# A change to a kernel

A Trainium2 kernel in raw Bass. Each change is traced through the code before it is run; then its result is given, and at the end why.

## The inputs

From the reference program:

~~~python
kernel_name = 'mk_seq_postln_d1_jaxref_r8_8e675a'
~~~

The reference program's inputs, by name, type and shape:

~~~text
L0_attn_x: float32 [4, 512, 256]
L0_attn_Wq: float32 [256, 256]
L0_attn_bq: float32 [256]
L0_attn_Wk: float32 [256, 256]
L0_attn_bk: float32 [256]
L0_attn_Wv: float32 [256, 256]
L0_attn_bv: float32 [256]
L0_attn_Wo: float32 [256, 256]
L0_attn_bo: float32 [256]
L0_ffn_w_gate: float32 [256, 8]
L0_ffn_w_gate_up: float32 [8, 256, 256]
L0_ffn_w_down: float32 [8, 128, 256]
L0_ffn_w_sh_gate_up: float32 [256, 1024]
L0_ffn_w_sh_down: float32 [512, 256]
~~~

## The kernel

This version passes the check below. Parts that the changes do not touch are left out, as marked.

~~~python
from contextlib import ExitStack
import numpy as np
import concourse.bass as bass
from concourse import mybir
F32 = mybir.dt.float32
F32R = mybir.dt.float32r
BF16 = mybir.dt.bfloat16
I32 = mybir.dt.int32
U32 = mybir.dt.uint32
ALU = mybir.AluOpType
ACT = mybir.ActivationFunctionType
AX = mybir.AxisListType
P = 128
NB, SEQ, D = 4, 512, 256
KD = D // P
NH, DH = 16, 16
HB = P // DH
NE, TOPK, IM, IS = 8, 2, 128, 512
CS = IS // P
TB = SEQ // P
T = NB * TB
TOK = NB * SEQ
NT = -(-((TOK * TOPK + NE * (P - 1)) // P) // 4) * 4
NSLOT = NT * P
EPS_ATT, EPS_LN = 1e-6, 1e-5
AW = KD * 2 * D + KD * D + KD * D
WKV, WQ, WO = 0, KD * 2 * D, KD * 2 * D + KD * D
SH_GU = 0
SH_DN = SH_GU + KD * 2 * IS
EX = SH_DN + CS * D
EX_W = KD * 2 * IM + D
FW = EX + NE * EX_W
CHUNK = 512
NCH = FW // CHUNK
RING = 4
WORDS = NT // RING + 1
WORD_TILES = RING + 2
NTW = (WORDS + 1) * RING
E_BITS = (NE - 1).bit_length()
C_ID, C_BLK = 0, P
C_HEAD = C_BLK + P
C_DEC = C_HEAD + HB
C_EPS = C_DEC + TB
C_IOTA = C_EPS + TB
C_TRI = C_IOTA + NE
C_TILE = C_TRI + P
NC_ = C_TILE + NTW
RSQRT_MAGIC = 0x5F3759DF
def build(nc, xT, x, watt, batt, bq, wffn, wgate, consts, out):
    x_scat = nc.dram_tensor("x_slots", [NSLOT, D], F32).ap()
    y_scat = nc.dram_tensor("y_slots", [NSLOT, D], F32).ap()
    ctx = ExitStack()
    with ctx:
        def sb(name, shape, dt=F32):
            return ctx.enter_context(nc.sbuf_tensor(name, shape, dt))
        def sem(name):
            return ctx.enter_context(nc.semaphore(name))
        cst = sb("cst", [P, NC_])
        tri = sb("tri", [P, P], BF16)
        ones = sb("ones", [P, P], BF16)
# ... lines 61 to 68 left out
        stage = sb("stage", [P, 2, CHUNK])
        xt_raw = sb("xt_raw", [P, 2, KD, SEQ])
        xt_hi = sb("xt_hi", [P, 2, KD, SEQ], F32R)
        xt_lo = sb("xt_lo", [P, 2, KD, SEQ], F32R)
        x1 = sb("x1", [P, T, D])
        wa_raw = x1[:, T // 2:, :].rearrange("p t d -> p (t d)")
        k_sb = sb("k_sb", [P, TB, D])
        v_sb = sb("v_sb", [P, TB, KD, P + 1])
        q_t = sb("q_t", [P, KD, SEQ])
        kvm = sb("kvm", [P, KD, P + HB])
        z = sb("z", [P, 2, KD, HB])
        o_sb = sb("o_sb", [P, TB, D])
        ot_hi = sb("ot_hi", [P, KD, SEQ], F32R)
        ot_lo = sb("ot_lo", [P, KD, SEQ], F32R)
        x1_t = sb("x1_t", [P, KD, SEQ])
        x1t_hi = sb("x1t_hi", [P, NB, KD, SEQ], F32R)
        x1t_lo = sb("x1t_lo", [P, NB, KD, SEQ], F32R)
        stat = sb("stat", [P, TB, 6])
        mv = sb("mv", [P, TB, 2])
        nw = sb("nw", [P, 5, TB])
        nwi = sb("nwi", [P, TB], I32)
        logit = sb("logit", [P, T, NE])
        top_v = sb("top_v", [P, T, 8])
        top_i = sb("top_i", [P, T, 8], U32)
        ix_f = sb("ix_f", [P, T, TOPK])
# ... lines 94 to 97 left out
        slot = sb("slot", [P, TOPK, T], U32)
        w_top = sb("w_top", [P, TOPK, T])
        wtmp = sb("wtmp", [P, 3, T])
        cnt = sb("cnt", [P, 6, NE])
        cnt_i = sb("cnt_i", [P, 2, NE], I32)
        te_c = sb("te_c", [1, NTW, NE])
        te_f = sb("te_f", [1, NTW])
        te_w = sb("te_w", [1, WORDS])
        te_i = sb("te_i", [1, WORDS], I32)
        b_raw = k_sb[0:33, 0:3, :].rearrange("p a d -> p (a d)")
        stage_zero = x1t_hi[:, NB - 1, :, :].rearrange("p k n -> p (k n)").bitcast(F32)
        sg, hf = xt_raw[:, 0], xt_raw[:, 1]
        hh_hi = xt_hi[:, :, :, :].rearrange("p a k n -> p (a k) n")
        hh_lo = xt_lo[:, :, :, :].rearrange("p a k n -> p (a k) n")
        xg = o_sb
        ey = x1_t[:, :, :].rearrange("p k (a n) -> p (k a) n", a=2)
        xe_hi, xe_lo = (o[:, 0, :].rearrange("p (a k n) -> p a k n", a=2, k=KD) for o in (ot_hi, ot_lo))
        he_hi, he_lo = (o[:, 1, 0:2 * IM].rearrange("p (a n) -> p a n", a=2) for o in (ot_hi, ot_lo))
        eg = q_t[:, 0, 0:2 * IM].rearrange("p (a n) -> p a n", a=2)
        eh = q_t[:, 1, 0:2 * IM].rearrange("p (a n) -> p a n", a=2)
        g_1 = k_sb
        g_2 = v_sb[:, :, :, :].rearrange("p t k n -> p (t k n)")[:, 0:TB * D].rearrange(
            "p (t d) -> p t d", t=TB)
        ident = cst[:, C_ID:C_ID + P]
        blk = cst[:, C_BLK:C_BLK + P]
        headm = cst[:, C_HEAD:C_HEAD + HB]
        bank = [ctx.enter_context(nc.psum_tensor(f"bank{i}", [P, 512], F32)) for i in range(8)]
        names = """b_cleared cst_in bias_in small_in watt_in0 watt_in1 watt_in2 res_in0 res_in1 res_in2 res_in3
# ... lines 126 to 129 left out
            hot_out rank_mm slots_out exp_in exp_out te_out scattered0 scattered1 scattered2 scattered3
            sgu_mm sg_out sh_out shh_out shl_out sdn_mm sres_out
            xt_e_mm xe_hi_out xe_lo_out egu_mm eg_out eh_out eht_mm he_hi_out he_lo_out ey_mm ey_out
            gath0 gath1 gath2 gath3 acc_out ln_out fin_out stored
            dve_chain pool_chain act_chain tail_norm""".split()
        S = {n: sem(n) for n in names}
        xg_in = [sem(f"xg_in{u}") for u in range(RING)]
        ey_st = [sem(f"ey_st{u}") for u in range(RING)]
        gath = [S[f"gath{u}"] for u in range(TB)]
        xt_in = [S["xt_in0"], S["xt_in1"]]
        stage_in = [S["stage_in0"], S["stage_in1"]]
        block = ctx.enter_context(nc.Block())
        @block.sync
        def _(sp):
            def load_xt(b):
                sp.dma_start(xt_raw[:, b % 2], xT[b].rearrange("p (k n) -> p k n", k=KD)).then_inc(xt_in[b % 2], 16)
            def load_res(b):
                sp.dma_start(x1[:, b * TB:(b + 1) * TB, :], x[b].rearrange("(t p) d -> p t d", p=P)
                             ).then_inc(S[f"res_in{b}"], 16)
            load_xt(0)
            sp.dma_start(wa_raw[:, WKV:WQ], watt[:, WKV:WQ]).then_inc(S["watt_in0"], 16)
            sp.dma_start(wa_raw[:, WQ:WO], watt[:, WQ:WO]).then_inc(S["watt_in1"], 16)
            load_xt(1)
            sp.dma_start(wa_raw[:, WO:AW], watt[:, WO:AW]).then_inc(S["watt_in2"], 16)
            load_res(0)
            load_res(1)
            def load_chunk(i):
                if i >= 2:
                    sp.wait_ge(S["wf_split"], 2 * (i - 1))
                sp.dma_start(stage[:, i % 2, :], wffn[:, i * CHUNK:(i + 1) * CHUNK]).then_inc(stage_in[i % 2], 16)
            for i in range(NCH):
                if i == 6:
                    sp.wait_ge(S["ow_split"], 2)
                    load_res(2)
                    load_res(3)
                if i in (5, 8):
                    b = 2 if i == 5 else 3
                    sp.wait_ge(S["xhi_ready"], b - 1)
                    sp.wait_ge(S["xlo_ready"], b - 1)
                    load_xt(b)
                load_chunk(i)
            for b in range(NB):
                sp.wait_ge(S[f"scattered{b}"], 16 * TOPK * TB)
            def load_tile(j, u, first=False):
                if not first:
                    sp.wait_ge(S["xt_e_mm"], j - RING + 1)
                sp.dma_start(xg[:, u, :], x_scat[bass.ds(j * P, P), :]).then_inc(xg_in[u], 16)
            def store_tile(j, u):
                sp.wait_ge(S["ey_out"], j + 1)
                sp.dma_start(y_scat[bass.ds(j * P, P), :], ey[:, u, :]).then_inc(ey_st[u], 16)
            for u in range(RING):
                load_tile(u, u, first=True)
            LAG = 3
            for u in range(LAG):
                load_tile(RING + u, u)
            with sp.Fori(0, NT // RING - 2) as i:
                for v in range(RING):
                    load_tile(i * RING + (RING + LAG + v), (LAG + v) % RING)
                    store_tile(i * RING + v, v)
            load_tile(NT - 1, RING - 1)
            for j in range(NT - 2 * RING, NT):
                store_tile(j, j % RING)
            for b in range(NB):
                sp.wait_ge(S["fin_out"], TB * (b + 1))
                sp.dma_start(out[b].rearrange("(t p) d -> p t d", p=P), x1[:, b * TB:(b + 1) * TB, :]
                             ).then_inc(S["stored"], 16)
            sp.wait_ge(S["stored"], 16 * NB)
            for u in range(RING):
                sp.wait_ge(ey_st[u], 16 * (NT // RING))
        @block.tensor
        def _(pe):
            mm = nc.tensor.matmul
# ... lines 202 to 310 left out
            def shared_gu(b, c):
                i = b * CS + c
                if c == 0:
                    pe.wait_ge(S["x1hi_out"], KD * (b + 1))
                    pe.wait_ge(S["x1lo_out"], KD * (b + 1))
                if i >= 2:
                    pe.wait_ge(S["sh_out"], i - 1)
                for g in range(2):
                    o = bank[2 * (i % 2) + g][:, :]
                    for k in range(KD):
                        w = slice(SH_GU + k * 2 * IS + g * IS + c * P, SH_GU + k * 2 * IS + g * IS + (c + 1) * P)
                        last = split3(o, wf_hi[:, w], wf_lo[:, w], x1t_hi[:, b, k, :], x1t_lo[:, b, k, :],
                                      k == 0, k == KD - 1)
                last.then_inc(S["sgu_mm"], 1)
            def shared_dn(b):
                pe.wait_ge(S["shh_out"], CS * (b + 1))
                pe.wait_ge(S["shl_out"], CS * (b + 1))
                for t in range(TB):
                    if b >= 1:
                        pe.wait_ge(S["sres_out"], TB * (b - 1) + 2 * (t // 2) + 2)
                    o = bank[5 + t // 2][:, (t % 2) * D:(t % 2 + 1) * D]
                    for c in range(CS):
                        w = slice(SH_DN + c * D, SH_DN + (c + 1) * D)
                        n = slice(t * P, (t + 1) * P)
                        last = split3(o, hh_hi[:, c, n], hh_lo[:, c, n], wf_hi[:, w], wf_lo[:, w], c == 0, c == CS - 1)
                    if t % 2:
                        last.then_inc(S["sdn_mm"], 1)
# ... lines 338 to 376 left out
            shared_dn(0)
            for c in range(1, CS):
                shared_gu(1, c)
            shared_dn(1)
            def e_transposed(j, u, rounds, first=False):
                pe.wait_ge(xg_in[u], 16 * rounds)
                if not first:
                    pe.wait_ge(S["xe_lo_out"], j - 1)
                o = bank[(4, 7)[u % 2]]
                for k in range(KD):
                    last = nc.tensor.transpose(o[:, k * P:(k + 1) * P], xg[:, u, k * P:(k + 1) * P], ident)
                last.then_inc(S["xt_e_mm"], 1)
            def weights_of(q):
                word = pe.value_load(te_i[0:1, bass.ds(q, 1)], min_val=0, max_val=(1 << (E_BITS * WORD_TILES)) - 1)
                return [((word >> (E_BITS * n)) & (NE - 1)) * EX_W + EX for n in range(WORD_TILES)]
# ... lines 392 to 402 left out
            def e_h_transposed(j, u, first=False):
                pe.wait_ge(S["eh_out"], j + 1)
                if not first:
                    pe.wait_ge(S["he_lo_out"], j - 1)
                nc.tensor.transpose(bank[2 + u % 2][:, 0:P], eh[:, u % 2, :], ident).then_inc(S["eht_mm"], 1)
            def e_down(j, u, w, first=False):
# ... lines 409 to 413 left out
                split3(bank[5 + u % 2][:, 0:D], he_hi[:, u % 2, :], he_lo[:, u % 2, :], wf_hi[:, bass.ds(at, D)],
                       wf_lo[:, bass.ds(at, D)], True, True).then_inc(S["ey_mm"], 1)
            pe.wait_ge(S["te_out"], 1)
            pe.wait_ge(S["wf_split"], 2 * NCH)
            pe.wait_ge(S["sres_out"], 2 * TB)
            pe.wait_ge(S["sh_out"], 2 * CS)
            at0, at1, at2 = weights_of(0)[RING - 1:]
            e_transposed(0, 0, 1, first=True)
            e_transposed(1, 1, 1, first=True)
# ... lines 423 to 439 left out
            for s in range(NT - 2, NT + 1):
# ... lines 441 to 443 left out
                    e_h_transposed(s, s % RING)
                e_down(s - 1, (s - 1) % RING, at[s - NT + 2])
            pe.wait_ge(S["ey_out"], NT)
            shared_gu(2, 0)
            for c in range(1, CS):
                shared_gu(2, c)
            shared_gu(3, 0)
            shared_dn(2)
            for c in range(1, CS):
                shared_gu(3, c)
            shared_dn(3)
        @block.scalar
        def _(act):
            copy, activation = nc.scalar.copy, nc.scalar.activation
            chain = [0]
            def link(ins):
                chain[0] += 1
                ins.then_inc(S["act_chain"], 1)
                act.wait_ge(S["act_chain"], chain[0])
# ... lines 463 to 493 left out
                    copy(ot_hi[:, m, :], bank[(4, 7)[m]][:, :]).then_inc(S["ot_hi_out"], 1)
            def x1f_out(b):
                act.wait_ge(S["x1t_mm"], b + 1)
                if b >= 1:
                    act.wait_ge(S["lg_mm"], b)
                    act.wait_ge(S["x1lo_out"], KD * b)
                for m in range(KD):
                    copy(x1_t[:, m, :], bank[2 + m][:, :]).then_inc(S["x1f_out"], 1)
                act.wait_ge(S["x1f_out"], KD * (b + 1))
                if b == NB - 1:
                    act.wait_ge(S["zero_in"], 16 * (NT // RING))
                for m in range(KD):
                    copy(x1t_hi[:, b, m, :], x1_t[:, m, :]).then_inc(S["x1hi_out"], 1)
            split_x_hi(0)
            act.wait_ge(S["cst_in"], 16)
            for t in range(TB):
                kv_out(0, t)
# ... lines 511 to 524 left out
            def shared_sg(b, c):
                i = b * CS + c
                act.wait_ge(S["sgu_mm"], i + 1)
                if i >= 2:
                    act.wait_ge(S["sh_out"], i - 1)
                activation(sg[:, i % 2, :], bank[2 * (i % 2)][:, :], ACT.Silu).then_inc(S["sg_out"], 1)
            def shared_hh(b, c):
                i = b * CS + c
                act.wait_ge(S["sh_out"], i + 1)
                if c == 0 and b >= 1:
                    act.wait_ge(S["sdn_mm"], 2 * b)
                copy(hh_hi[:, c, :], hf[:, i % 2, :]).then_inc(S["shh_out"], 1)
# ... lines 537 to 545 left out
            activation(wtmp[:, 1, :], wtmp[:, 0, :], ACT.Exp).then_inc(S["exp_out"], 1)
            shared_sg(0, 3)
            shared_hh(0, 3)
            for c in range(CS):
                shared_sg(1, c)
                shared_hh(1, c)
            def e_x_hi(j, u, first=False):
                act.wait_ge(S["xt_e_mm"], j + 1)
                if not first:
# ... lines 555 to 567 left out
            def e_y(j, u, rounds):
                act.wait_ge(S["ey_mm"], j + 1)
                if rounds is not None:
                    act.wait_ge(ey_st[u], 16 * rounds)
                copy(ey[:, u, :], bank[5 + u % 2][:, 0:D]).then_inc(S["ey_out"], 1)
# ... lines 573 to 605 left out
                e_y(s - 1, (s - 1) % RING, (s - 1) // RING)
            def apply_norm(b, t):
                act.wait_ge(S["ln_out"], b + 1)
                activation(x1[:, b * TB + t, :], x1[:, b * TB + t, :], ACT.Identity, scale=nw[:, 1, t:t + 1],
                           bias=nw[:, 3, t:t + 1]).then_inc(S["fin_out"], 1)
            for b in (2, 3):
                for c in range(CS):
                    shared_sg(b, c)
                    shared_hh(b, c)
                    if (b, c) == (2, CS - 1):
                        for t in range(TB):
                            apply_norm(0, t)
                    if (b, c) == (3, 1):
                        for t in range(TB):
                            apply_norm(1, t)
                    if (b, c) == (3, CS - 1):
                        for t in range(TB):
                            apply_norm(2, t)
            for t in range(TB):
                apply_norm(3, t)
        @block.vector
        def _(dve):
            v = nc.vector
            chain = [0]
            def link(ins):
                chain[0] += 1
                ins.then_inc(S["dve_chain"], 1)
                dve.wait_ge(S["dve_chain"], chain[0])
# ... lines 634 to 648 left out
            S_ = v.tensor_tensor(b_row[32:33, :], b_raw[32:33, :], b_row[32:33, :].bitcast(F32), ALU.subtract)
# ... lines 650 to 685 left out
                    dve.wait_ge(S["ot_hi_out"], KD * b + m + 1)
                    v.tensor_tensor(ot_lo[:, m, :], bank[(4, 7)[m]][:, :], ot_hi[:, m, :].bitcast(F32),
                                    ALU.subtract).then_inc(S["ot_lo_out"], 1)
            def rstd(n=TB):
                va, y, t, m = nw[:, 0, :], nw[:, 1, :], nw[:, 2, :], nw[:, 3, :]
                link(v.tensor_scalar(va, mv[:, :, 1], EPS_LN, None, ALU.add))
                link(v.tensor_scalar(nwi[:, :], va.bitcast(I32), 1, None, ALU.logical_shift_right))
                link(v.tensor_scalar(y.bitcast(I32), nwi[:, :], -1.0, float(RSQRT_MAGIC), ALU.mult, ALU.add))
                for _ in range(3):
                    link(v.scalar_tensor_tensor(t, y, -0.5, y, ALU.mult, ALU.mult))
                    link(v.tensor_tensor(t, t, va, ALU.mult))
                    link(v.scalar_tensor_tensor(y, t, 1.5, y, ALU.add, ALU.mult))
                return v.scalar_tensor_tensor(m, mv[:, :, 0], -1.0, y, ALU.mult, ALU.mult)
            def r_out(b, t):
                dve.wait_ge(S["y_mm"], TB * b + t + 1)
                if t == 0:
                    dve.wait_ge(S[f"res_in{b}"], 16)
                r = x1[:, b * TB + t, :]
                v.tensor_tensor(r, bank[5 + t % 2][:, 0:D], r, ALU.add).then_inc(S["r_out"], 1)
                dve.wait_ge(S["r_out"], TB * b + t + 1)
                link(v.bn_stats(stat[:, t, :], r))
                return v.bn_aggr(mv[:, t, :], stat[:, t, :])
            def x1_out(b):
                for t in range(TB):
                    last = r_out(b, t)
                link(last)
                link(rstd())
                for t in range(TB):
                    r = x1[:, b * TB + t, :]
                    v.tensor_scalar(r, r, nw[:, 1, t:t + 1], nw[:, 3, t:t + 1], ALU.mult, ALU.add
                                    ).then_inc(S["x1_out"], 1)
            def top_two(b):
                dve.wait_ge(S["lg_mm"], b + 1)
# ... lines 719 to 734 left out
            def shared_h(b, c):
                i = b * CS + c
                dve.wait_ge(S["sg_out"], i + 1)
                if i >= 2:
                    dve.wait_ge(S["shh_out"], i - 1)
                v.tensor_tensor(hf[:, i % 2, :], bank[2 * (i % 2) + 1][:, :], sg[:, i % 2, :], ALU.mult
                                ).then_inc(S["sh_out"], 1)
            def shared_lo(b, c):
                i = b * CS + c
                dve.wait_ge(S["shh_out"], i + 1)
                v.tensor_tensor(hh_lo[:, c, :], hf[:, i % 2, :], hh_hi[:, c, :].bitcast(F32), ALU.subtract
                                ).then_inc(S["shl_out"], 1)
            def shared_out(b):
                for t in range(TB):
                    if t % 2 == 0:
                        dve.wait_ge(S["sdn_mm"], 2 * b + t // 2 + 1)
                    r = x1[:, b * TB + t, :]
                    if b < 2 and t == 0:
                        dve.wait_ge(S[f"scattered{b}"], 16 * TOPK * TB)
                    v.tensor_tensor(r, bank[5 + t // 2][:, (t % 2) * D:(t % 2 + 1) * D], r, ALU.add
                                    ).then_inc(S["sres_out"], 1)
            def route():
                link(v.tensor_copy(ix_f[:, :, :], top_i[:, :, 0:TOPK]))
                iota = cst[:, C_IOTA:C_IOTA + NE].unsqueeze(1).broadcast_to([P, T, NE])
                for j in range(TOPK):
                    link(v.tensor_tensor(hot[:, j, :].rearrange("p (t e) -> p t e", t=T), iota,
                                         ix_f[:, :, j:j + 1].broadcast_to([P, T, NE]), ALU.is_equal))
                v.tensor_tensor(hot_m[:, :], hot[:, 0, :], hot[:, 1, :], ALU.add).then_inc(S["hot_out"], 1)
                v.tensor_tensor(wtmp[:, 0, :], top_v[:, :, 1], top_v[:, :, 0], ALU.subtract).then_inc(S["tail_norm"], 1)
            def slots():
# ... lines 765 to 776 left out
                for j in range(TOPK):
                    link(v.tensor_tensor(hot[:, j, :], hot[:, j, :], pos[:, :], ALU.mult))
                    link(v.tensor_reduce(slot_f[:, j, :], hot[:, j, :].rearrange("p (t e) -> p t e", t=T), AX.X, ALU.add))
                v.tensor_copy(slot[:, :, :], slot_f[:, :, :]).then_inc(S["slots_out"], 1)
                link(v.tensor_tensor(te_c[:, :, :], c[0:1, 2, :].unsqueeze(1).broadcast_to([1, NTW, NE]),
                                     cst[0:1, C_TILE:C_TILE + NTW].unsqueeze(2).broadcast_to([1, NTW, NE]), ALU.is_le))
                link(v.tensor_reduce(te_f[:, :], te_c[:, :, :], AX.X, ALU.add))
                link(v.tensor_scalar(te_f[:, :], te_f[:, :], float(NE - 1), None, ALU.min))
                def column(n):
                    return te_f[:, :].rearrange("p (q w) -> p q w", w=RING)[:, n // RING:n // RING + WORDS, n % RING]
                link(v.tensor_copy(te_w[:, :], column(WORD_TILES - 1)))
                for n in reversed(range(WORD_TILES - 1)):
                    dst = te_w if n else te_i
# ... lines 790 to 813 left out
            for c in range(1, CS):
                shared_h(1, c)
                shared_lo(1, c)
            shared_out(1)
            def e_x_lo(j, u, first=False):
                dve.wait_ge(S["xe_hi_out"], j + 1)
                if not first:
                    dve.wait_ge(S["egu_mm"], j - 1)
# ... lines 822 to 852 left out
            for s in (NT - 2, NT - 1):
                e_h_lo(s, s % RING)
            def combine(b, t):
                dve.wait_ge(gath[t], 32 * (b + 1))
                i = b * TB + t
                dve.wait_ge(S["sres_out"], i + 1)
                r = x1[:, i, :]
                link(v.scalar_tensor_tensor(r, g_1[:, t, :], w_top[:, 0, i:i + 1], r, ALU.mult, ALU.add))
                v.scalar_tensor_tensor(r, g_2[:, t, :], w_top[:, 1, i:i + 1], r, ALU.mult, ALU.add
                                       ).then_inc(S["acc_out"], 1)
                dve.wait_ge(S["acc_out"], i + 1)
                link(v.bn_stats(stat[:, t, :], r))
                if b >= 1 and t == 0:
                    dve.wait_ge(S["fin_out"], TB * b)
                link(v.bn_aggr(mv[:, t, :], stat[:, t, :]))
                if t == TB - 1:
                    rstd().then_inc(S["ln_out"], 1)
            for c in range(CS):
                shared_h(2, c)
                shared_lo(2, c)
                combine(0, c)
            shared_h(3, 0)
            shared_out(2)
            shared_lo(3, 0)
            combine(1, 0)
            combine(1, 1)
            shared_h(3, 1)
            shared_lo(3, 1)
            combine(1, 2)
            combine(1, 3)
            shared_h(3, 2)
            shared_lo(3, 2)
            combine(2, 0)
            combine(2, 1)
            shared_h(3, 3)
            shared_lo(3, 3)
            combine(2, 2)
            combine(2, 3)
            shared_out(3)
            for t in range(TB):
                combine(3, t)
        @block.gpsimd
        def _(pool):
            g = nc.gpsimd
            g.memset(stage_zero, 0.0).then_inc(S["pool_chain"], 1)
            pool.wait_ge(S["pool_chain"], 1)
            for j in range(0, NT, RING):
                pool.dma_start(x_scat[j * P:(j + RING) * P, :].rearrange("(a p) d -> p a d", p=P),
                               stage_zero.rearrange("p (a d) -> p a d", a=RING)).then_inc(S["zero_in"], 16)
            def split_x_lo(b):
                pool.wait_ge(S["xhi_ready"], b + 1)
                for k in range(KD):
                    last = g.tensor_tensor(xt_lo[:, b % 2, k, :], xt_raw[:, b % 2, k, :],
                                           xt_hi[:, b % 2, k, :].bitcast(F32), ALU.subtract)
                last.then_inc(S["xlo_ready"], 1)
            def split_chunk(i):
                pool.wait_ge(stage_in[i % 2], 16 * (i // 2 + 1))
                c = slice(i * CHUNK, (i + 1) * CHUNK)
                g.tensor_copy(wf_hi[:, c], stage[:, i % 2, :]).then_inc(S["wf_split"], 1)
                pool.wait_ge(S["wf_split"], 2 * i + 1)
                g.tensor_tensor(wf_lo[:, c], stage[:, i % 2, :], wf_hi[:, c].bitcast(F32), ALU.subtract
                                ).then_inc(S["wf_split"], 1)
            def x1_lo(b):
                pool.wait_ge(S["x1hi_out"], KD * (b + 1))
                for m in range(KD):
                    g.tensor_tensor(x1t_lo[:, b, m, :], x1_t[:, m, :], x1t_hi[:, b, m, :].bitcast(F32),
                                    ALU.subtract).then_inc(S["x1lo_out"], 1)
            per = -(-NCH // NB)
            split_x_lo(0)
            split_x_lo(1)
            done = 0
            for b in range(NB):
                if b >= 1:
                    x1_lo(b - 1)
                for _ in range(per):
                    if done < NCH:
                        split_chunk(done)
                        done += 1
                if b + 2 < NB:
                    split_x_lo(b + 2)
            x1_lo(NB - 1)
            pool.wait_ge(S["zero_in"], 16 * (NT // RING))
            pool.wait_ge(S["slots_out"], 1)
            pool.wait_ge(S["x1_out"], T)
            for t in range(T):
                for j in range(TOPK):
                    pool.indirect_dma_start(out=x_scat, out_offset=bass.IndirectOffsetOnAxis(ap=slot[:, j, t:t + 1], axis=0),
                                            in_=x1[:, t, :], in_offset=None).then_inc(S[f"scattered{t // TB}"], 16)
            for u in range(RING):
                pool.wait_ge(ey_st[u], 16 * (NT // RING))
            for i in range(T):
                b, t = divmod(i, TB)
                if b >= 1:
                    pool.wait_ge(S["acc_out"], i - TB + 1)
                for j, dst in enumerate((g_1, g_2)):
                    pool.indirect_dma_start(out=dst[:, t, :], out_offset=None, in_=y_scat,
                                            in_offset=bass.IndirectOffsetOnAxis(ap=slot[:, j, i:i + 1], axis=0)
                                            ).then_inc(gath[t], 16)
def constants():
    p = np.arange(P)
    c = np.zeros((P, NC_), np.float32)
# ... lines 954 to 959 left out
    c[:, C_IOTA:C_IOTA + NE] = np.arange(NE)
    c[:, C_TRI:C_TRI + P] = p[:, None] < p[None, :]
    c[:, C_TILE:C_TILE + NTW] = np.arange(NTW) - (RING - 1)
    return c
def rows(w):
    return w.reshape(-1, P, w.shape[-1]).transpose(1, 0, 2).reshape(P, -1)
def kernel(**inputs):
# ... lines 967 to 985 left out
    aps = [nc.dram_tensor(f"in_{n}", v.shape, mybir.dt.from_np(v.dtype), kind="ExternalInput").ap()
           for n, v in arrays.items()]
    out = nc.dram_tensor("out_0", [NB, SEQ, D], F32, kind="ExternalOutput").ap()
# ... lines 989 to 992 left out
~~~

## The check

Each version is built for the chip and then run in the instruction-level simulator with its race detector on. The run must end, and the outputs must be finite and agree with the reference within bounds. A version can fail by a data race, a semaphore race, a deadlock, NaN or inf, wrong values, a read of memory that it has not written, or a refusal by the build. The simulator fills memory that was never written with NaN and refuses most reads of bytes that still belong to an earlier tile.

## Change 1, to the kernel above

~~~diff
--- before.py
+++ after.py
@@ -32,6 +32,11 @@
 FW = EX + NE * EX_W
 CHUNK = 512
 NCH = FW // CHUNK
+TAG = 2
+DT = D + TAG
+FILLS = 5
+TAG_LOADS = 4
+UNIT = 2
 RING = 4
 WORDS = NT // RING + 1
 WORD_TILES = RING + 2
@@ -44,11 +49,13 @@
 C_IOTA = C_EPS + TB
 C_TRI = C_IOTA + NE
 C_TILE = C_TRI + P
-NC_ = C_TILE + NTW
+C_TOK = C_TILE + NTW
+C_FILL = C_TOK + T
+NC_ = C_FILL + TAG
 RSQRT_MAGIC = 0x5F3759DF
 def build(nc, xT, x, watt, batt, bq, wffn, wgate, consts, out):
-    x_scat = nc.dram_tensor("x_slots", [NSLOT, D], F32).ap()
-    y_scat = nc.dram_tensor("y_slots", [NSLOT, D], F32).ap()
+    x_scat = nc.dram_tensor("x_slots", [NSLOT, DT], F32).ap()
+    y_scat = nc.dram_tensor("y_pairs", [2 * (TOK + P), D], F32).ap()
     ctx = ExitStack()
     with ctx:
         def sb(name, shape, dt=F32):
@@ -70,8 +77,8 @@
         xt_raw = sb("xt_raw", [P, 2, KD, SEQ])
         xt_hi = sb("xt_hi", [P, 2, KD, SEQ], F32R)
         xt_lo = sb("xt_lo", [P, 2, KD, SEQ], F32R)
-        x1 = sb("x1", [P, T, D])
-        wa_raw = x1[:, T // 2:, :].rearrange("p t d -> p (t d)")
+        x1 = sb("x1", [P, T, DT])
+        wa_raw = x1[:, T // 2:, :].rearrange("p t d -> p (t d)")[:, 0:AW]
         k_sb = sb("k_sb", [P, TB, D])
         v_sb = sb("v_sb", [P, TB, KD, P + 1])
         q_t = sb("q_t", [P, KD, SEQ])
@@ -84,9 +91,8 @@
         x1t_hi = sb("x1t_hi", [P, NB, KD, SEQ], F32R)
         x1t_lo = sb("x1t_lo", [P, NB, KD, SEQ], F32R)
         stat = sb("stat", [P, TB, 6])
-        mv = sb("mv", [P, TB, 2])
-        nw = sb("nw", [P, 5, TB])
-        nwi = sb("nwi", [P, TB], I32)
+        mv = sb("mv", [P, 2, TB, 2])
+        nw = sb("nw", [P, 2, 4, TB])
         logit = sb("logit", [P, T, NE])
         top_v = sb("top_v", [P, T, 8])
         top_i = sb("top_i", [P, T, 8], U32)
@@ -100,12 +106,15 @@
         wtmp = sb("wtmp", [P, 3, T])
         cnt = sb("cnt", [P, 6, NE])
         cnt_i = sb("cnt_i", [P, 2, NE], I32)
-        te_c = sb("te_c", [1, NTW, NE])
-        te_f = sb("te_f", [1, NTW])
+        te_c = k_sb[:, 0:2, :].rearrange("p a d -> p (a d)")[:, 0:NTW * NE].rearrange("p (t e) -> p t e", e=NE)
+        te_f = sb("te_f", [P, NTW])
+        tag = sb("tag", [P, NT, TAG])
+        dst_f = sb("dst_f", [P, NT])
+        dst = sb("dst", [P, NT], U32)
         te_w = sb("te_w", [1, WORDS])
         te_i = sb("te_i", [1, WORDS], I32)
         b_raw = k_sb[0:33, 0:3, :].rearrange("p a d -> p (a d)")
-        stage_zero = x1t_hi[:, NB - 1, :, :].rearrange("p k n -> p (k n)").bitcast(F32)
+        fill = x1_t[:, 0, 0:DT]
         sg, hf = xt_raw[:, 0], xt_raw[:, 1]
         hh_hi = xt_hi[:, :, :, :].rearrange("p a k n -> p (a k) n")
         hh_lo = xt_lo[:, :, :, :].rearrange("p a k n -> p (a k) n")
@@ -115,9 +124,14 @@
         he_hi, he_lo = (o[:, 1, 0:2 * IM].rearrange("p (a n) -> p a n", a=2) for o in (ot_hi, ot_lo))
         eg = q_t[:, 0, 0:2 * IM].rearrange("p (a n) -> p a n", a=2)
         eh = q_t[:, 1, 0:2 * IM].rearrange("p (a n) -> p a n", a=2)
-        g_1 = k_sb
-        g_2 = v_sb[:, :, :, :].rearrange("p t k n -> p (t k n)")[:, 0:TB * D].rearrange(
-            "p (t d) -> p t d", t=TB)
+        pair = [k_sb[:, :, :].rearrange("p t d -> p (t d)"),
+                v_sb[:, :, :, :].rearrange("p t k n -> p (t k n)")[:, 0:2 * UNIT * D],
+                o_sb[:, :, :].rearrange("p t d -> p (t d)"),
+                x1_t[:, :, :].rearrange("p k n -> p (k n)"),
+                q_t[:, :, :].rearrange("p k n -> p (k n)"),
+                stage[:, :, :].rearrange("p a n -> p (a n)")]
+        PAIRS = len(pair)
+        pair = [o.rearrange("p (i j d) -> p i j d", i=UNIT, j=TOPK) for o in pair]
         ident = cst[:, C_ID:C_ID + P]
         blk = cst[:, C_BLK:C_BLK + P]
         headm = cst[:, C_HEAD:C_HEAD + HB]
@@ -130,21 +144,33 @@
             hot_out rank_mm slots_out exp_in exp_out te_out scattered0 scattered1 scattered2 scattered3
             sgu_mm sg_out sh_out shh_out shl_out sdn_mm sres_out
             xt_e_mm xe_hi_out xe_lo_out egu_mm eg_out eh_out eht_mm he_hi_out he_lo_out ey_mm ey_out
-            gath0 gath1 gath2 gath3 acc_out ln_out fin_out stored
+            fill_made tags_out dst_out bn_out acc_out ln_out fin_out stored
             dve_chain pool_chain act_chain tail_norm""".split()
         S = {n: sem(n) for n in names}
         xg_in = [sem(f"xg_in{u}") for u in range(RING)]
         ey_st = [sem(f"ey_st{u}") for u in range(RING)]
-        gath = [S[f"gath{u}"] for u in range(TB)]
+        pair_in = [sem(f"pair_in{n}") for n in range(T // UNIT)]
+        tag_in = [sem(f"tag_in{n}") for n in range(TAG_LOADS)]
         xt_in = [S["xt_in0"], S["xt_in1"]]
         stage_in = [S["stage_in0"], S["stage_in1"]]
+        def rstd(v, link, h):
+            va, y, t, m = (nw[:, h, n, :] for n in range(4))
+            link(v.tensor_scalar(va, mv[:, h, :, 1], EPS_LN, None, ALU.add))
+            link(v.tensor_scalar(y.bitcast(I32), va.bitcast(I32), -0.5, float(RSQRT_MAGIC), ALU.mult, ALU.add))
+            for _ in range(3):
+                link(v.tensor_tensor(t, y, y, ALU.mult))
+                link(v.tensor_tensor(t, t, va, ALU.mult))
+                link(v.tensor_scalar(t, t, -0.5, 1.5, ALU.mult, ALU.add))
+                link(v.tensor_tensor(y, t, y, ALU.mult))
+            link(v.tensor_tensor(m, mv[:, h, :, 0], y, ALU.mult))
+            return v.tensor_scalar(m, m, -1.0, None, ALU.mult)
         block = ctx.enter_context(nc.Block())
         @block.sync
         def _(sp):
             def load_xt(b):
                 sp.dma_start(xt_raw[:, b % 2], xT[b].rearrange("p (k n) -> p k n", k=KD)).then_inc(xt_in[b % 2], 16)
             def load_res(b):
-                sp.dma_start(x1[:, b * TB:(b + 1) * TB, :], x[b].rearrange("(t p) d -> p t d", p=P)
+                sp.dma_start(x1[:, b * TB:(b + 1) * TB, 0:D], x[b].rearrange("(t p) d -> p t d", p=P)
                              ).then_inc(S[f"res_in{b}"], 16)
             load_xt(0)
             sp.dma_start(wa_raw[:, WKV:WQ], watt[:, WKV:WQ]).then_inc(S["watt_in0"], 16)
@@ -158,6 +184,12 @@
                     sp.wait_ge(S["wf_split"], 2 * (i - 1))
                 sp.dma_start(stage[:, i % 2, :], wffn[:, i * CHUNK:(i + 1) * CHUNK]).then_inc(stage_in[i % 2], 16)
             for i in range(NCH):
+                if i < FILLS:
+                    if i == 0:
+                        sp.wait_ge(S["fill_made"], 1)
+                    n = NT // FILLS
+                    sp.dma_start(x_scat[i * n * P:(i + 1) * n * P, :].rearrange("(a p) d -> p a d", p=P),
+                                 fill.unsqueeze(1).broadcast_to([P, n, DT])).then_inc(S["zero_in"], 16)
                 if i == 6:
                     sp.wait_ge(S["ow_split"], 2)
                     load_res(2)
@@ -173,29 +205,28 @@
             def load_tile(j, u, first=False):
                 if not first:
                     sp.wait_ge(S["xt_e_mm"], j - RING + 1)
-                sp.dma_start(xg[:, u, :], x_scat[bass.ds(j * P, P), :]).then_inc(xg_in[u], 16)
-            def store_tile(j, u):
-                sp.wait_ge(S["ey_out"], j + 1)
-                sp.dma_start(y_scat[bass.ds(j * P, P), :], ey[:, u, :]).then_inc(ey_st[u], 16)
+                sp.dma_start(xg[:, u, :], x_scat[bass.ds(j * P, P), 0:D]).then_inc(xg_in[u], 16)
             for u in range(RING):
                 load_tile(u, u, first=True)
-            LAG = 3
-            for u in range(LAG):
-                load_tile(RING + u, u)
-            with sp.Fori(0, NT // RING - 2) as i:
+            for n in range(TAG_LOADS):
+                j = slice(n * NT // TAG_LOADS, (n + 1) * NT // TAG_LOADS)
+                sp.dma_start(tag[:, j, :], x_scat.rearrange("(t p) d -> p t d", p=P)[:, j, D:DT]).then_inc(tag_in[n], 16)
+            with sp.Fori(0, NT // RING - 1) as i:
                 for v in range(RING):
-                    load_tile(i * RING + (RING + LAG + v), (LAG + v) % RING)
-                    store_tile(i * RING + v, v)
-            load_tile(NT - 1, RING - 1)
-            for j in range(NT - 2 * RING, NT):
-                store_tile(j, j % RING)
+                    load_tile(i * RING + (RING + v), v)
+            for u in range(RING):
+                sp.wait_ge(ey_st[u], 16 * (NT // RING))
+            for n in range(T // UNIT):
+                if n >= PAIRS:
+                    sp.wait_ge(S["acc_out"], UNIT * (n - PAIRS + 1))
+                rows = slice(2 * n * UNIT * P, 2 * (n + 1) * UNIT * P)
+                sp.dma_start(pair[n % PAIRS].rearrange("p i j d -> p i (j d)"),
+                             y_scat[rows, :].rearrange("(i p j) d -> p i (j d)", p=P, j=TOPK)).then_inc(pair_in[n], 16)
             for b in range(NB):
                 sp.wait_ge(S["fin_out"], TB * (b + 1))
-                sp.dma_start(out[b].rearrange("(t p) d -> p t d", p=P), x1[:, b * TB:(b + 1) * TB, :]
+                sp.dma_start(out[b].rearrange("(t p) d -> p t d", p=P), x1[:, b * TB:(b + 1) * TB, 0:D]
                              ).then_inc(S["stored"], 16)
             sp.wait_ge(S["stored"], 16 * NB)
-            for u in range(RING):
-                sp.wait_ge(ey_st[u], 16 * (NT // RING))
         @block.tensor
         def _(pe):
             mm = nc.tensor.matmul
@@ -377,7 +408,11 @@
             shared_dn(0)
             for c in range(1, CS):
                 shared_gu(1, c)
+            shared_gu(2, 0)
             shared_dn(1)
+            for c in range(1, CS):
+                shared_gu(2, c)
+            shared_dn(2)
             def e_transposed(j, u, rounds, first=False):
                 pe.wait_ge(xg_in[u], 16 * rounds)
                 if not first:
@@ -415,8 +450,8 @@
                        wf_lo[:, bass.ds(at, D)], True, True).then_inc(S["ey_mm"], 1)
             pe.wait_ge(S["te_out"], 1)
             pe.wait_ge(S["wf_split"], 2 * NCH)
-            pe.wait_ge(S["sres_out"], 2 * TB)
-            pe.wait_ge(S["sh_out"], 2 * CS)
+            pe.wait_ge(S["sres_out"], 3 * TB)
+            pe.wait_ge(S["sh_out"], 3 * CS)
             at0, at1, at2 = weights_of(0)[RING - 1:]
             e_transposed(0, 0, 1, first=True)
             e_transposed(1, 1, 1, first=True)
@@ -444,12 +479,7 @@
                     e_h_transposed(s, s % RING)
                 e_down(s - 1, (s - 1) % RING, at[s - NT + 2])
             pe.wait_ge(S["ey_out"], NT)
-            shared_gu(2, 0)
-            for c in range(1, CS):
-                shared_gu(2, c)
-            shared_gu(3, 0)
-            shared_dn(2)
-            for c in range(1, CS):
+            for c in range(CS):
                 shared_gu(3, c)
             shared_dn(3)
         @block.scalar
@@ -494,14 +524,14 @@
                     copy(ot_hi[:, m, :], bank[(4, 7)[m]][:, :]).then_inc(S["ot_hi_out"], 1)
             def x1f_out(b):
                 act.wait_ge(S["x1t_mm"], b + 1)
+                if b == 0:
+                    act.wait_ge(S["zero_in"], 16 * FILLS)
                 if b >= 1:
                     act.wait_ge(S["lg_mm"], b)
                     act.wait_ge(S["x1lo_out"], KD * b)
                 for m in range(KD):
                     copy(x1_t[:, m, :], bank[2 + m][:, :]).then_inc(S["x1f_out"], 1)
                 act.wait_ge(S["x1f_out"], KD * (b + 1))
-                if b == NB - 1:
-                    act.wait_ge(S["zero_in"], 16 * (NT // RING))
                 for m in range(KD):
                     copy(x1t_hi[:, b, m, :], x1_t[:, m, :]).then_inc(S["x1hi_out"], 1)
             split_x_hi(0)
@@ -546,9 +576,10 @@
             activation(wtmp[:, 1, :], wtmp[:, 0, :], ACT.Exp).then_inc(S["exp_out"], 1)
             shared_sg(0, 3)
             shared_hh(0, 3)
-            for c in range(CS):
-                shared_sg(1, c)
-                shared_hh(1, c)
+            for b in (1, 2):
+                for c in range(CS):
+                    shared_sg(b, c)
+                    shared_hh(b, c)
             def e_x_hi(j, u, first=False):
                 act.wait_ge(S["xt_e_mm"], j + 1)
                 if not first:
@@ -606,23 +637,15 @@
                 e_y(s - 1, (s - 1) % RING, (s - 1) // RING)
             def apply_norm(b, t):
                 act.wait_ge(S["ln_out"], b + 1)
-                activation(x1[:, b * TB + t, :], x1[:, b * TB + t, :], ACT.Identity, scale=nw[:, 1, t:t + 1],
-                           bias=nw[:, 3, t:t + 1]).then_inc(S["fin_out"], 1)
-            for b in (2, 3):
-                for c in range(CS):
-                    shared_sg(b, c)
-                    shared_hh(b, c)
-                    if (b, c) == (2, CS - 1):
-                        for t in range(TB):
-                            apply_norm(0, t)
-                    if (b, c) == (3, 1):
-                        for t in range(TB):
-                            apply_norm(1, t)
-                    if (b, c) == (3, CS - 1):
-                        for t in range(TB):
-                            apply_norm(2, t)
-            for t in range(TB):
-                apply_norm(3, t)
+                r = x1[:, b * TB + t, 0:D]
+                activation(r, r, ACT.Identity, scale=nw[:, b % 2, 1, t:t + 1], bias=nw[:, b % 2, 3, t:t + 1]
+                           ).then_inc(S["fin_out"], 1)
+            for c in range(CS):
+                shared_sg(3, c)
+                shared_hh(3, c)
+            for b in range(NB):
+                for t in range(TB):
+                    apply_norm(b, t)
         @block.vector
         def _(dve):
             v = nc.vector
@@ -686,33 +709,23 @@
                     dve.wait_ge(S["ot_hi_out"], KD * b + m + 1)
                     v.tensor_tensor(ot_lo[:, m, :], bank[(4, 7)[m]][:, :], ot_hi[:, m, :].bitcast(F32),
                                     ALU.subtract).then_inc(S["ot_lo_out"], 1)
-            def rstd(n=TB):
-                va, y, t, m = nw[:, 0, :], nw[:, 1, :], nw[:, 2, :], nw[:, 3, :]
-                link(v.tensor_scalar(va, mv[:, :, 1], EPS_LN, None, ALU.add))
-                link(v.tensor_scalar(nwi[:, :], va.bitcast(I32), 1, None, ALU.logical_shift_right))
-                link(v.tensor_scalar(y.bitcast(I32), nwi[:, :], -1.0, float(RSQRT_MAGIC), ALU.mult, ALU.add))
-                for _ in range(3):
-                    link(v.scalar_tensor_tensor(t, y, -0.5, y, ALU.mult, ALU.mult))
-                    link(v.tensor_tensor(t, t, va, ALU.mult))
-                    link(v.scalar_tensor_tensor(y, t, 1.5, y, ALU.add, ALU.mult))
-                return v.scalar_tensor_tensor(m, mv[:, :, 0], -1.0, y, ALU.mult, ALU.mult)
             def r_out(b, t):
                 dve.wait_ge(S["y_mm"], TB * b + t + 1)
                 if t == 0:
                     dve.wait_ge(S[f"res_in{b}"], 16)
-                r = x1[:, b * TB + t, :]
+                r = x1[:, b * TB + t, 0:D]
                 v.tensor_tensor(r, bank[5 + t % 2][:, 0:D], r, ALU.add).then_inc(S["r_out"], 1)
                 dve.wait_ge(S["r_out"], TB * b + t + 1)
                 link(v.bn_stats(stat[:, t, :], r))
-                return v.bn_aggr(mv[:, t, :], stat[:, t, :])
+                return v.bn_aggr(mv[:, 0, t, :], stat[:, t, :])
             def x1_out(b):
                 for t in range(TB):
                     last = r_out(b, t)
                 link(last)
-                link(rstd())
+                link(rstd(v, link, 0))
                 for t in range(TB):
-                    r = x1[:, b * TB + t, :]
-                    v.tensor_scalar(r, r, nw[:, 1, t:t + 1], nw[:, 3, t:t + 1], ALU.mult, ALU.add
+                    r = x1[:, b * TB + t, 0:D]
+                    v.tensor_scalar(r, r, nw[:, 0, 1, t:t + 1], nw[:, 0, 3, t:t + 1], ALU.mult, ALU.add
                                     ).then_inc(S["x1_out"], 1)
             def top_two(b):
                 dve.wait_ge(S["lg_mm"], b + 1)
@@ -748,13 +761,15 @@
                 for t in range(TB):
                     if t % 2 == 0:
                         dve.wait_ge(S["sdn_mm"], 2 * b + t // 2 + 1)
-                    r = x1[:, b * TB + t, :]
-                    if b < 2 and t == 0:
+                    r = x1[:, b * TB + t, 0:D]
+                    if t == 0:
                         dve.wait_ge(S[f"scattered{b}"], 16 * TOPK * TB)
                     v.tensor_tensor(r, bank[5 + t // 2][:, (t % 2) * D:(t % 2 + 1) * D], r, ALU.add
                                     ).then_inc(S["sres_out"], 1)
             def route():
                 link(v.tensor_copy(ix_f[:, :, :], top_i[:, :, 0:TOPK]))
+                v.tensor_copy(x1[:, :, D], cst[:, C_TOK:C_TOK + T]).then_inc(S["tags_out"], 1)
+                v.tensor_copy(x1[:, :, D + 1], ix_f[:, :, 0]).then_inc(S["tags_out"], 1)
                 iota = cst[:, C_IOTA:C_IOTA + NE].unsqueeze(1).broadcast_to([P, T, NE])
                 for j in range(TOPK):
                     link(v.tensor_tensor(hot[:, j, :].rearrange("p (t e) -> p t e", t=T), iota,
@@ -778,12 +793,12 @@
                     link(v.tensor_tensor(hot[:, j, :], hot[:, j, :], pos[:, :], ALU.mult))
                     link(v.tensor_reduce(slot_f[:, j, :], hot[:, j, :].rearrange("p (t e) -> p t e", t=T), AX.X, ALU.add))
                 v.tensor_copy(slot[:, :, :], slot_f[:, :, :]).then_inc(S["slots_out"], 1)
-                link(v.tensor_tensor(te_c[:, :, :], c[0:1, 2, :].unsqueeze(1).broadcast_to([1, NTW, NE]),
-                                     cst[0:1, C_TILE:C_TILE + NTW].unsqueeze(2).broadcast_to([1, NTW, NE]), ALU.is_le))
+                link(v.tensor_tensor(te_c[:, :, :], c[:, 2, :].unsqueeze(1).broadcast_to([P, NTW, NE]),
+                                     cst[:, C_TILE:C_TILE + NTW].unsqueeze(2).broadcast_to([P, NTW, NE]), ALU.is_le))
                 link(v.tensor_reduce(te_f[:, :], te_c[:, :, :], AX.X, ALU.add))
                 link(v.tensor_scalar(te_f[:, :], te_f[:, :], float(NE - 1), None, ALU.min))
                 def column(n):
-                    return te_f[:, :].rearrange("p (q w) -> p q w", w=RING)[:, n // RING:n // RING + WORDS, n % RING]
+                    return te_f[0:1, :].rearrange("p (q w) -> p q w", w=RING)[:, n // RING:n // RING + WORDS, n % RING]
                 link(v.tensor_copy(te_w[:, :], column(WORD_TILES - 1)))
                 for n in reversed(range(WORD_TILES - 1)):
                     dst = te_w if n else te_i
@@ -814,7 +829,18 @@
             for c in range(1, CS):
                 shared_h(1, c)
                 shared_lo(1, c)
+            shared_h(2, 0)
             shared_out(1)
+            shared_lo(2, 0)
+            for c in range(1, CS):
+                shared_h(2, c)
+                shared_lo(2, c)
+            shared_out(2)
+            for n in range(TAG_LOADS):
+                j = slice(n * NT // TAG_LOADS, (n + 1) * NT // TAG_LOADS)
+                dve.wait_ge(tag_in[n], 16)
+                link(v.tensor_tensor(dst_f[:, j], tag[:, j, 1], te_f[:, j.start + RING - 1:j.stop + RING - 1], ALU.not_equal))
+                v.tensor_tensor(dst[:, j], dst_f[:, j], tag[:, j, 0], ALU.add).then_inc(S["dst_out"], 1)
             def e_x_lo(j, u, first=False):
                 dve.wait_ge(S["xe_hi_out"], j + 1)
                 if not first:
@@ -853,52 +879,34 @@
             for s in (NT - 2, NT - 1):
                 e_h_lo(s, s % RING)
             def combine(b, t):
-                dve.wait_ge(gath[t], 32 * (b + 1))
                 i = b * TB + t
+                dve.wait_ge(pair_in[i // UNIT], 16)
                 dve.wait_ge(S["sres_out"], i + 1)
-                r = x1[:, i, :]
-                link(v.scalar_tensor_tensor(r, g_1[:, t, :], w_top[:, 0, i:i + 1], r, ALU.mult, ALU.add))
-                v.scalar_tensor_tensor(r, g_2[:, t, :], w_top[:, 1, i:i + 1], r, ALU.mult, ALU.add
+                r, y = x1[:, i, 0:D], pair[i // UNIT % PAIRS]
+                link(v.scalar_tensor_tensor(r, y[:, i % UNIT, 0, :], w_top[:, 0, i:i + 1], r, ALU.mult, ALU.add))
+                v.scalar_tensor_tensor(r, y[:, i % UNIT, 1, :], w_top[:, 1, i:i + 1], r, ALU.mult, ALU.add
                                        ).then_inc(S["acc_out"], 1)
                 dve.wait_ge(S["acc_out"], i + 1)
                 link(v.bn_stats(stat[:, t, :], r))
-                if b >= 1 and t == 0:
-                    dve.wait_ge(S["fin_out"], TB * b)
-                link(v.bn_aggr(mv[:, t, :], stat[:, t, :]))
-                if t == TB - 1:
-                    rstd().then_inc(S["ln_out"], 1)
+                if b >= 2 and t == 0:
+                    dve.wait_ge(S["ln_out"], b - 1)
+                v.bn_aggr(mv[:, b % 2, t, :], stat[:, t, :]).then_inc(S["bn_out"], 1)
             for c in range(CS):
-                shared_h(2, c)
-                shared_lo(2, c)
-                combine(0, c)
-            shared_h(3, 0)
-            shared_out(2)
-            shared_lo(3, 0)
-            combine(1, 0)
-            combine(1, 1)
-            shared_h(3, 1)
-            shared_lo(3, 1)
-            combine(1, 2)
-            combine(1, 3)
-            shared_h(3, 2)
-            shared_lo(3, 2)
-            combine(2, 0)
-            combine(2, 1)
-            shared_h(3, 3)
-            shared_lo(3, 3)
-            combine(2, 2)
-            combine(2, 3)
+                shared_h(3, c)
+                shared_lo(3, c)
+                for t in range(3 * c, 3 * (c + 1)):
+                    combine(t // TB, t % TB)
             shared_out(3)
             for t in range(TB):
                 combine(3, t)
         @block.gpsimd
         def _(pool):
             g = nc.gpsimd
-            g.memset(stage_zero, 0.0).then_inc(S["pool_chain"], 1)
-            pool.wait_ge(S["pool_chain"], 1)
-            for j in range(0, NT, RING):
-                pool.dma_start(x_scat[j * P:(j + RING) * P, :].rearrange("(a p) d -> p a d", p=P),
-                               stage_zero.rearrange("p (a d) -> p a d", a=RING)).then_inc(S["zero_in"], 16)
+            g.memset(fill[:, 0:D], 0.0).then_inc(S["pool_chain"], 1)
+            pool.wait_ge(S["cst_in"], 16)
+            g.tensor_copy(fill[:, D:DT], cst[:, C_FILL:C_FILL + TAG]).then_inc(S["pool_chain"], 1)
+            pool.wait_ge(S["pool_chain"], 2)
+            pool.sem_inc(S["fill_made"], 1)
             def split_x_lo(b):
                 pool.wait_ge(S["xhi_ready"], b + 1)
                 for k in range(KD):
@@ -931,23 +939,31 @@
                 if b + 2 < NB:
                     split_x_lo(b + 2)
             x1_lo(NB - 1)
-            pool.wait_ge(S["zero_in"], 16 * (NT // RING))
+            pool.wait_ge(S["zero_in"], 16 * FILLS)
             pool.wait_ge(S["slots_out"], 1)
+            pool.wait_ge(S["tags_out"], 2)
             pool.wait_ge(S["x1_out"], T)
             for t in range(T):
                 for j in range(TOPK):
                     pool.indirect_dma_start(out=x_scat, out_offset=bass.IndirectOffsetOnAxis(ap=slot[:, j, t:t + 1], axis=0),
                                             in_=x1[:, t, :], in_offset=None).then_inc(S[f"scattered{t // TB}"], 16)
-            for u in range(RING):
-                pool.wait_ge(ey_st[u], 16 * (NT // RING))
-            for i in range(T):
-                b, t = divmod(i, TB)
-                if b >= 1:
-                    pool.wait_ge(S["acc_out"], i - TB + 1)
-                for j, dst in enumerate((g_1, g_2)):
-                    pool.indirect_dma_start(out=dst[:, t, :], out_offset=None, in_=y_scat,
-                                            in_offset=bass.IndirectOffsetOnAxis(ap=slot[:, j, i:i + 1], axis=0)
-                                            ).then_inc(gath[t], 16)
+            def send(j, u):
+                pool.wait_ge(S["ey_out"], j + 1)
+                pool.indirect_dma_start(out=y_scat, out_offset=bass.IndirectOffsetOnAxis(ap=dst[:, j:j + 1], axis=0),
+                                        in_=ey[:, u, :], in_offset=None).then_inc(ey_st[u], 16)
+            pool.wait_ge(S["dst_out"], TAG_LOADS)
+            for j in range(NT):
+                send(j, j % RING)
+            chain = [2]
+            def link(ins):
+                chain[0] += 1
+                ins.then_inc(S["pool_chain"], 1)
+                pool.wait_ge(S["pool_chain"], chain[0])
+            for b in range(NB):
+                pool.wait_ge(S["bn_out"], TB * (b + 1))
+                if b >= 2:
+                    pool.wait_ge(S["fin_out"], TB * (b - 1))
+                rstd(g, link, b % 2).then_inc(S["ln_out"], 1)
 def constants():
     p = np.arange(P)
     c = np.zeros((P, NC_), np.float32)
@@ -960,6 +976,8 @@
     c[:, C_IOTA:C_IOTA + NE] = np.arange(NE)
     c[:, C_TRI:C_TRI + P] = p[:, None] < p[None, :]
     c[:, C_TILE:C_TILE + NTW] = np.arange(NTW) - (RING - 1)
+    c[:, C_TOK:C_TOK + T] = 2 * (np.arange(T)[None, :] * P + p[:, None])
+    c[:, C_FILL:C_FILL + TAG] = np.stack([2 * (TOK + p), -np.ones(P)], axis=1)
     return c
 def rows(w):
     return w.reshape(-1, P, w.shape[-1]).transpose(1, 0, 2).reshape(P, -1)
~~~

### Trace

1. The hunks in order.
- Constants: DT=258, FILLS=5, TAG_LOADS=4, UNIT=2; `cst` gains C_TOK and C_FILL.
- DRAM: `x_scat` rows are 258 wide; `y_scat` has 4352 rows in token-pair order.
- SBUF: `x1` is widened, `wa_raw` trimmed, `mv` and `nw` doubled. `te_c` moves into `k_sb`, `te_f` covers 128 partitions, and `tag`, `dst_f`, `dst` are new. `fill` lies in `x1_t`; six `pair` buffers alias old ones.
- Semaphores: `gath` goes; `pair_in`, `tag_in`, `fill_made`, `tags_out`, `dst_out`, `bn_out` come. `rstd` is shared by two engines.
- SP: fills, tag loads, pair loads; the tile stores (`store_tile`) leave SP. PE, ACT, DVE: shared batch 2 moves before the experts. DVE: tags, destinations, combine. Pool: fill making, `send`, final `rstd`.

2. Sizes. NT=40, NSLOT=5120, NTW=48, NCH=18. Fills cover 5*8=40 tiles; tag loads cover 4*10=40. `wa_raw` needs AW=2048 of 8*258=2064. `te_c` takes 48*8=384 of 512 values. Each pair buffer needs 1024 values: `k_sb`, `o_sb`, `x1_t`, `q_t`, `stage` have 1024 and `v_sb` has 1032. New tensors add a few hundred bytes per partition, while the old `te_c` gave back 1536. Sizes close.

3. Does `fill` get overwritten early, or read before it is written? Pool writes 0:D and D:DT, waits `pool_chain` 2, then increments `fill_made`; SP waits for 1. ACT's first write of `x1_t` waits `zero_in` 80, five complete DMAs. Pool's scatters also wait 80. The bytes are ordered. `sem_inc` stands after a wait for both completions, so it is not an early signal.

4. Can ACT's wait for 80 close a cycle? Fill 4 is issued after `load_chunk(3)`, which waits `wf_split` 4, so Pool must split chunks 0 and 1. Pool first runs `split_x_lo(1)`, needing `xhi_ready` 2 from ACT. If ACT ran `split_x_hi(1)` only after `x1f_out(0)`, this would hang. ACT's order there is in left-out lines. `xt_hi` is double-buffered and xt(1) is loaded early, which fits an earlier split. No printed line shows a cycle; this stays an unseen dependency.

5. Tags. `route` writes `x1[:, :, D]` = 2*token and `x1[:, :, D+1]` = first expert, after the linked `ix_f`. Pool waits `tags_out` 2 and `x1_out` 16 before scattering 258-wide rows. The old `wa_raw` bytes under the tag columns are finished with by the time routing runs. Residual loads and output stores use 0:D. Does a left-out reader take `x1` whole? `x1_transposed` is not printed, so nothing is claimed.

6. Destinations. For tile j, `te_f[j+3]` compares against constant j. Tile 0 uses index 3, tile 20 index 23, tile 39 index 42 of 48. The first expert's copy gives `not_equal`=0 and row 2*token; the second gives 2*token+1. A filler has tag (2*(2048+p), -1), giving 4097+2p, at most 4351 of 4352. All 4096 data rows are written. `te_f` now needs `c[:, 2, :]` on all partitions; its writer in `slots` is left out, though `pos` already serves all partitions from those statistics.

7. Do two writes in one `send` share a row? In tile j the filler at row p carries its own p, so indices are unique, which the Trainium skill's DMA page requires of a scatter. Across sends, fillers of different tiles name the same dump rows. `e_y(j)` waits `ey_st[u]` for round j//4, so send j follows completion of send j-4, but sends j-1 and j are unordered. This is a genuine overlap on rows 4097 to 4351, and the skill does not give two DMAs any order. The rows are never read: pair loads stop at row 4096. Values cannot suffer; a detector resolving indirect rows could object. The existing unordered scatters into `x_scat` use distinct rows, so they do not settle it.

8. Tag load and expert streams. SP waits all four `scattered` semaphores, loads tiles 0..3, then tags on four separate semaphores. DVE waits each at 16; Pool waits `dst_out` 4. `load_tile` at j=4 waits `xt_e_mm` 1, j=20 waits 17, j=39 waits 36: the previous slot use has been transposed. The Fori runs i=0..8, ending at j=39. `ey_st[u]` reaches 160 from ten sends.

9. Shared batch 2. PE issues gu(2,0), dn(1), gu(2,1..3), dn(2). gu(2,0), i=8, waits `sh_out` 7. ACT `shared_hh(2,0)` waits `sdn_mm` 4, so dn(1) has read `hh_hi`; DVE `shared_lo(2,0)` waits `shh_out` 9, after that. DVE runs `shared_h(2,0)` before `shared_out(1)`, and neither waits on the other's later work. dn(2) waits `sres_out` 6 and 8, from `shared_out(1)`. `shared_out(2)` waits `scattered2`, which Pool issues independently. Experts wait `sres_out` 12 and `sh_out` 12, which frees banks 0 to 3 and 5, 6. No cycle.

10. Pair loads. They follow all `ey_st` at 160, which implies every `ey` copy was read, every `xg` and `eh` transpose ended, and DVE finished `te_c`. `stage` was last read by Pool splits before its sends. n=6 waits `acc_out` 2 and n=7 waits 4, exactly both tokens of pairs 0 and 1. The layout `(i p j) d` places token tile i, partition p, choice j where `combine` reads it, with `pair_in[n]` 16. DVE combines 0..11 with `sres_out` already 12, then `shared_out(3)`, then 12..15. Ordered.

11. Norm. Pool waits `bn_out` 4, 8, 12, 16. DVE's `mv` reuse at b=2 waits `ln_out` 1, at b=3 waits 2. Pool's `nw` reuse at b=2 waits `fin_out` 4, at b=3 waits 8. Early DVE uses of `nw[:, 0]` precede `bn_out`. `pool_chain` starts from 2, matching the two earlier increments. `stat` is reused four combines later, with linked later DVE instructions between; the Trainium skill's PSUM page states VectorE's queue is strict FIFO.

12. Are Pool's operands legal? All are SBUF, F32 or a bitcast I32 with arithmetic ops. The magic step computes -0.5*bits+magic in fp32: for va=1.0, 1065353216 gives about 1064786400, a seed near 0.966, and three Newton steps finish. The dropped shift changes nothing of weight.

13. Forecast weighing. No certain fault appears. The possible ones are the overlapping dump-row writes of step 7 (B), then ACT's order in step 4 (D). For a pass, the riskiest new access is the read of `y_scat` into aliased buffers, closed by `sp.wait_ge(ey_st[u], 16 * (NT // RING))`. A pass is the likelier result.

Verdict before the run: it passes the check (chance of passing: 69 in 100).

### Result

The version failed with a data race.

~~~text
RaceCondition: Single-core race (core 0)
WRITE(y_pairs) without proper synchronization with prior op WRITE(y_pairs) that updates ey_st3 to 144, but this WRITE only waited on ey_st3 >= 128. Both are SDMA packets (numbered per (queue, engine) ring, over the whole run, in the order their producers registered them): prior is packet #67 on SWDGE queue 0 (qPoolDynamic) engine 5; current is packet #68 on SWDGE queue 0 (qPoolDynamic) engine 5: same ring (engine 5), but no packet from #67 up to (not including) #68 carries DMB or WB, and a bit on the later packet itself orders nothing before it. Remedy: DMB or WB on the earlier packet (or one  [cut]
Prior Instruction I-5196 :  PL DMACopy out=[dt.float32@y_pairs_set:[[256, 4352], [1, 256]]] in=[dt.float32@x1_t_set+768:[[1024, 128], [1, 256]], dt.uint32@dst_set+35:[[40, 128], [1, 1]], R[Pool_last_index_5194]] queue=qPoolDynamic mode=Copy oob_is_err=True cce_op=AluOpType.bypass single_packet=False ant_dge_precooked=False  update:S[ey_st3]+=16
Current Instruction I-5200 :  PL DMACopy out=[dt.float32@y_pairs_set:[[256, 4352], [1, 256]]] in=[dt.float32@x1_t_set:[[1024, 128], [1, 256]], dt.uint32@dst_set+36:[[40, 128], [1, 1]], R[Pool_last_index_5198]] queue=qPoolDynamic mode=Copy oob_is_err=True cce_op=AluOpType.bypass single_packet=False ant_dge_precooked=False  update:S[ey_st0]+=16
~~~

## Trying a fix

Step 7 found this fault: the message's two `y_pairs` writes are `send(35, 3)` and `send(36, 0)`, columns 35 and 36 of `dst`. Send 35 brings `ey_st3` to 144, but send 36 is ordered only after 128. A repair must order every send after the preceding one's completion.

~~~diff
--- before.py
+++ after.py
@@ -950,4 +950,6 @@
             def send(j, u):
                 pool.wait_ge(S["ey_out"], j + 1)
+                if j >= 1:
+                    pool.wait_ge(ey_st[(j - 1) % RING], 16 * ((j - 1) // RING + 1))
                 pool.indirect_dma_start(out=y_scat, out_offset=bass.IndirectOffsetOnAxis(ap=dst[:, j:j + 1], axis=0),
                                         in_=ey[:, u, :], in_offset=None).then_inc(ey_st[u], 16)
~~~

Before send 36 Pool now waits for `ey_st[3]` at 16*(35//4+1) = 144, the full completion of send 35; by induction every earlier send has landed too. The next increment of each awaited semaphore comes from a later Pool send, so the counts are exact and no cycle arises. What remains is a hidden fault further on, in the pair loads, the `stat` reuse or the norm arithmetic on Pool. Chance of passing: 82 in 100.

The patched version passed the check.

The run confirms that ordering each send behind the preceding one's completion removes the race; it was not run on a chip. The added wait cures the fault but adds more order than needed, since sends whose rows differ now wait too, and the overlap of sends in the ring is given up. "A repair must order every send" is too strong: distinct filler rows per tile would also do.

## Why change 1 failed

The deciding rule is in the message and in the Trainium skill's DMA page: not even the same ring orders two DMAs' writes; a completion semaphore does. Before the change, `store_tile` wrote tile j to its own rows from `bass.ds(j * P, P)`, so stores in flight together could not share a row.

On a chip only dump rows would be disputed. The pair loads read rows 0 to 4095, and the ring waits `sp.wait_ge(ey_st[u], 16 * (NT // RING))` cover all sends. By the code, only the checker objects.

The trace in hindsight. Step 7 reached the cause and rightly said that values cannot suffer and that a detector could object. Step 13 went wrong in weighing it: it ranked the overlap as merely possible and forecast a pass, while the check fails on a data race in DRAM whether or not anyone reads the bytes.

The count was available: 2*2048=4096 real copies in 5120 slots leave 1024 fillers, spread over only 128 dump rows. Rows must repeat across tiles, and `pool.wait_ge(S["ey_out"], j + 1)` orders a send only behind earlier rounds of the slots. The count alone does not place a repeat within four tiles, but it makes an unordered overlap to be expected; which pair is reported first depends on routing.

Step 4's possible hang in ACT's order did not occur in the run of the patched version, and the patch touches none of its lines. The counts of steps 8 and 10, `ey_st` 160 and `acc_out` 2 and 4, hold.

To carry over. When scatters send padding to shared dump rows, count the fillers against the rows and find the completion wait between any two DMAs that name one row. Unread rows spare the values, but this check still reports the unordered writes.
